# Cross-attention: rescheduled the rounding and low-part splitting of mixed contexts within the pipelined tile loop on the Scalar and Vector engines

A Trainium2 kernel in raw Bass, reviewed for correctness before it was run.

## The reference

~~~python
import numpy as np
import jax
import jax.numpy as jnp
def _softmax(x, axis=-1):
    return jax.nn.softmax(x, axis=axis)
def _gelu(x):
    return jax.nn.gelu(x, approximate=True)
def _silu(x):
    return jax.nn.silu(x)
def _sigmoid(x):
    return jax.nn.sigmoid(x)
def _layernorm(x, axis=-1, eps=1e-05):
    m = jnp.mean(x, axis=axis, keepdims=True)
    v = jnp.var(x, axis=axis, keepdims=True)
    return (x - m) / jnp.sqrt(v + eps)
def _scatter_add(tgt, idx, src, axis=0):
    return tgt.at[idx].add(src)
def _segment_sum(src, seg, n):
    return jax.ops.segment_sum(src, seg, n)
kernel_name = 'mk_perceiver_d1_seqx_r4_40e0aa'
def setup_inputs(seed: int=0):
    np.random.seed(seed)
    _w = jnp.asarray
    def _rec_inputs():
        import jax
        import jax.numpy as jnp
        _rk = jax.random.key(seed)
        x = -0.0002928 + 1 * jax.random.normal(jax.random.fold_in(_rk, 1), (64, 32, 512), jnp.float32)
        _lenS = 32 - jax.random.randint(jax.random.fold_in(_rk, 7), (64,), 0, max(1, 32 // 4) + 1, jnp.int32)
        _lenS2 = 257 - jax.random.randint(jax.random.fold_in(_rk, 8), (64,), 0, max(1, 257 // 4) + 1, jnp.int32)
        _ctx_512P = jax.random.normal(jax.random.fold_in(_rk, 11), (64, 16, 128), jnp.float32)
        _ctx_512c = jax.random.dirichlet(jax.random.fold_in(_rk, 511), 0.3 * jnp.ones((16,), jnp.float32), (64, 257))
        _ctx_512t = jnp.einsum('bsk,bkd->bsd', _ctx_512c, _ctx_512P)
        _ctx_512t = _ctx_512t * jax.lax.rsqrt(jnp.mean(jnp.square(_ctx_512t)) + 1e-12) * 0.953939
        ctx_512 = 0.000227908 + 0.99994 * (_ctx_512t + 0.3 * jax.random.normal(jax.random.fold_in(_rk, 611), (64, 257, 128), jnp.float32))
        return (x, ctx_512)
    x, ctx_512 = _rec_inputs()
    def _L0_xattn_setup():
        import jax, jax.numpy as jnp
        import numpy as np
        B, S, L = (2, 256, 256)
        DIM_Q, H, K, D_C, D_CQ, R = (512, 16, 128, 128, 384, 64)
        def _rope_tables(length, dim):
            inv = 1.0 / 10000.0 ** (jnp.arange(0, dim, 2, dtype=jnp.float32) / dim)
            f = jnp.arange(length, dtype=jnp.float32)[:, None] * inv[None, :]
            sin = jnp.repeat(jnp.sin(f), 2, axis=-1)
            cos = jnp.repeat(jnp.cos(f), 2, axis=-1)
            return (sin, cos)
        def _rotate_half(x):
            half = x.shape[-1] // 2
            return jnp.concatenate([-x[..., half:], x[..., :half]], axis=-1)
        def _apply_rope(x, sin, cos):
            return x * cos + _rotate_half(x) * sin
        key = jax.random.key(seed)
        ks = jax.random.split(key, 8)
        return {'hidden_q': jax.random.normal(ks[0], (B, S, DIM_Q), jnp.float32), 'kv_c': jax.random.normal(ks[1], (B, L, D_C), jnp.float32), 'Wq': jax.random.normal(ks[2], (H * K, DIM_Q), jnp.float32) / np.sqrt(DIM_Q).astype(np.float32), 'w_kc_q': jax.random.normal(ks[3], (H, K, D_CQ), jnp.float32) / np.sqrt(K).astype(np.float32), 'w_kc_kv': jax.random.normal(ks[4], (H, K, D_C), jnp.float32) / np.sqrt(K).astype(np.float32), 'W_qr': jax.random.normal(ks[5], (H, D_CQ, R), jnp.float32) / np.float32(np.sqrt(D_CQ) * np.sqrt(R)), 'W_kr': jax.random.normal(ks[6], (H, D_C, R), jnp.float32) / np.sqrt(D_C).astype(np.float32), 'Wo': jax.random.normal(ks[7], (DIM_Q, H * K), jnp.float32) / np.sqrt(H * K).astype(np.float32)}
    _L0_xattn_all = _L0_xattn_setup()
    _L0_xattn_in = {k: v for k, v in _L0_xattn_all.items() if k in ('Wq', 'w_kc_q', 'w_kc_kv', 'W_qr', 'W_kr', 'Wo')}
    del _L0_xattn_all
    def _L0_attn_setup():
        import jax, jax.numpy as jnp
        import numpy as np
        HIDDEN = 512
        NUM_HEADS = 16
        HEAD_DIM = HIDDEN // NUM_HEADS
        HARMONICS = 64
        def _holo_params(key, in_features, out_features, harmonics):
            kb, kp = jax.random.split(key)
            basis = jax.random.normal(kb, (harmonics, in_features), dtype=jnp.float32)
            basis = basis / jnp.linalg.norm(basis, axis=1, keepdims=True)
            phase = jax.random.normal(kp, (out_features, harmonics), dtype=jnp.float32) * 0.1
            amp = jnp.ones((out_features, harmonics), dtype=jnp.float32) / np.sqrt(harmonics).astype(np.float32)
            return (basis, phase, amp)
        def _holo_linear(x, basis, phase, amp):
            resonance = jnp.einsum('bsd,hd->bsh', x, basis)
            w = amp * jnp.cos(phase)
            return jnp.einsum('bsh,oh->bso', resonance, w)
        key = jax.random.key(seed)
        ks = jax.random.split(key, 5)
        hidden_states = jax.random.normal(ks[0], (2, 512, HIDDEN), dtype=jnp.float32)
        inp = {'hidden_states': hidden_states}
        for name, k in zip(('q', 'k', 'v', 'o'), ks[1:]):
            basis, phase, amp = _holo_params(k, HIDDEN, HIDDEN, HARMONICS)
            inp[f'basis_{name}'] = basis
            inp[f'phase_{name}'] = phase
            inp[f'amp_{name}'] = amp
        return inp
    _L0_attn_all = _L0_attn_setup()
    _L0_attn_in = {k: v for k, v in _L0_attn_all.items() if k in ('basis_q', 'phase_q', 'amp_q', 'basis_k', 'phase_k', 'amp_k', 'basis_v', 'phase_v', 'amp_v', 'basis_o', 'phase_o', 'amp_o')}
    del _L0_attn_all
    def _L0_ffn_setup():
        import jax, jax.numpy as jnp
        import numpy as np
        import math
        B, S, D = (2, 512, 512)
        P = 4
        PW = 2
        L = 2
        STD = 0.02
        EPS = 1e-05
        def _layer_norm(x, g, b):
            m = jnp.mean(x, axis=-1, keepdims=True)
            v = jnp.mean(jnp.square(x - m), axis=-1, keepdims=True)
            return (x - m) * jax.lax.rsqrt(v + EPS) * g + b
        key = jax.random.key(seed)
        ks = jax.random.split(key, 16)
        n = lambda k, shape: jax.random.normal(k, shape, dtype=jnp.float32) * STD
        inp = {'x': jax.random.normal(ks[0], (B, S, D), dtype=jnp.float32), 'amp_w': n(ks[1], (D, D)), 'amp_b': jnp.zeros((D,), jnp.float32), 'ph_w': n(ks[2], (D, D)), 'ph_b': jnp.zeros((D,), jnp.float32), 'ent_w': n(ks[3], (L, D, P * D)), 'ent_b': jnp.zeros((L, P * D), jnp.float32), 'ent_pw': n(ks[4], (L, P * D, D)), 'ent_pb': jnp.zeros((L, D), jnp.float32), 'path_w': n(ks[5], (L, PW, D, D)), 'path_b': jnp.zeros((L, PW, D), jnp.float32), 'phase': jax.random.normal(ks[6], (L, PW, D), dtype=jnp.float32), 'ln3_g': jnp.ones((L, D), jnp.float32), 'ln3_b': jnp.zeros((L, D), jnp.float32), 'ln4_g': jnp.ones((L, D), jnp.float32), 'ln4_b': jnp.zeros((L, D), jnp.float32)}
        return inp
    _L0_ffn_all = _L0_ffn_setup()
    _L0_ffn_in = {k: v for k, v in _L0_ffn_all.items() if k in ('amp_w', 'amp_b', 'ph_w', 'ph_b', 'ent_w', 'ent_b', 'ent_pw', 'ent_pb', 'path_w', 'path_b', 'phase', 'ln3_g', 'ln3_b', 'ln4_g', 'ln4_b')}
    del _L0_ffn_all
    return {'x': x, 'ctx_512': ctx_512, 'L0_xattn_Wq': _L0_xattn_in['Wq'], 'L0_xattn_w_kc_q': _L0_xattn_in['w_kc_q'], 'L0_xattn_w_kc_kv': _L0_xattn_in['w_kc_kv'], 'L0_xattn_W_qr': _L0_xattn_in['W_qr'], 'L0_xattn_W_kr': _L0_xattn_in['W_kr'], 'L0_xattn_Wo': _L0_xattn_in['Wo'], 'L0_attn_basis_q': _L0_attn_in['basis_q'], 'L0_attn_phase_q': _L0_attn_in['phase_q'], 'L0_attn_amp_q': _L0_attn_in['amp_q'], 'L0_attn_basis_k': _L0_attn_in['basis_k'], 'L0_attn_phase_k': _L0_attn_in['phase_k'], 'L0_attn_amp_k': _L0_attn_in['amp_k'], 'L0_attn_basis_v': _L0_attn_in['basis_v'], 'L0_attn_phase_v': _L0_attn_in['phase_v'], 'L0_attn_amp_v': _L0_attn_in['amp_v'], 'L0_attn_basis_o': _L0_attn_in['basis_o'], 'L0_attn_phase_o': _L0_attn_in['phase_o'], 'L0_attn_amp_o': _L0_attn_in['amp_o'], 'L0_ffn_amp_w': _L0_ffn_in['amp_w'], 'L0_ffn_amp_b': _L0_ffn_in['amp_b'], 'L0_ffn_ph_w': _L0_ffn_in['ph_w'], 'L0_ffn_ph_b': _L0_ffn_in['ph_b'], 'L0_ffn_ent_w': _L0_ffn_in['ent_w'], 'L0_ffn_ent_b': _L0_ffn_in['ent_b'], 'L0_ffn_ent_pw': _L0_ffn_in['ent_pw'], 'L0_ffn_ent_pb': _L0_ffn_in['ent_pb'], 'L0_ffn_path_w': _L0_ffn_in['path_w'], 'L0_ffn_path_b': _L0_ffn_in['path_b'], 'L0_ffn_phase': _L0_ffn_in['phase'], 'L0_ffn_ln3_g': _L0_ffn_in['ln3_g'], 'L0_ffn_ln3_b': _L0_ffn_in['ln3_b'], 'L0_ffn_ln4_g': _L0_ffn_in['ln4_g'], 'L0_ffn_ln4_b': _L0_ffn_in['ln4_b']}
def reference(x, ctx_512, L0_xattn_Wq, L0_xattn_w_kc_q, L0_xattn_w_kc_kv, L0_xattn_W_qr, L0_xattn_W_kr, L0_xattn_Wo, L0_attn_basis_q, L0_attn_phase_q, L0_attn_amp_q, L0_attn_basis_k, L0_attn_phase_k, L0_attn_amp_k, L0_attn_basis_v, L0_attn_phase_v, L0_attn_amp_v, L0_attn_basis_o, L0_attn_phase_o, L0_attn_amp_o, L0_ffn_amp_w, L0_ffn_amp_b, L0_ffn_ph_w, L0_ffn_ph_b, L0_ffn_ent_w, L0_ffn_ent_b, L0_ffn_ent_pw, L0_ffn_ent_pb, L0_ffn_path_w, L0_ffn_path_b, L0_ffn_phase, L0_ffn_ln3_g, L0_ffn_ln3_b, L0_ffn_ln4_g, L0_ffn_ln4_b):
    import jax
    import jax.numpy as jnp
    def _L0_xattn_ref(hidden_q, kv_c, Wq, w_kc_q, w_kc_kv, W_qr, W_kr, Wo):
        import jax, jax.numpy as jnp
        import numpy as np
        B, S, L = (2, 256, 256)
        DIM_Q, H, K, D_C, D_CQ, R = (512, 16, 128, 128, 384, 64)
        def _rope_tables(length, dim):
            inv = 1.0 / 10000.0 ** (jnp.arange(0, dim, 2, dtype=jnp.float32) / dim)
            f = jnp.arange(length, dtype=jnp.float32)[:, None] * inv[None, :]
            sin = jnp.repeat(jnp.sin(f), 2, axis=-1)
            cos = jnp.repeat(jnp.cos(f), 2, axis=-1)
            return (sin, cos)
        def _rotate_half(x):
            half = x.shape[-1] // 2
            return jnp.concatenate([-x[..., half:], x[..., :half]], axis=-1)
        def _apply_rope(x, sin, cos):
            return x * cos + _rotate_half(x) * sin
        Bv, Sv, _ = hidden_q.shape
        _, Lv, _ = kv_c.shape
        q_hk = (hidden_q @ Wq.T).reshape(Bv, Sv, H, K)
        q_big = jnp.einsum('bshk,hkq->bshq', q_hk, w_kc_q)
        sin_q, cos_q = _rope_tables(Sv, D_CQ)
        q_big = _apply_rope(q_big, sin_q[None, :, None, :], cos_q[None, :, None, :])
        sin_k, cos_k = _rope_tables(Lv, D_C)
        kv_r = _apply_rope(kv_c, sin_k[None], cos_k[None])
        q_r = jnp.einsum('bshq,hqr->bhsr', q_big, W_qr)
        k_r = jnp.einsum('bld,hdr->bhlr', kv_r, W_kr)
        scores = jnp.einsum('bhsr,bhlr->bhsl', q_r, k_r)
        attn = jax.nn.softmax(scores, axis=-1)
        ctx_c = jnp.einsum('bhsl,bld->bhsd', attn, kv_r)
        ctx_lat = jnp.einsum('bhsd,hkd->bhsk', ctx_c, w_kc_kv)
        ctx = ctx_lat.transpose(0, 2, 1, 3).reshape(Bv, Sv, H * K)
        return ctx @ Wo.T
    def _L0_attn_ref(hidden_states, basis_q, phase_q, amp_q, basis_k, phase_k, amp_k, basis_v, phase_v, amp_v, basis_o, phase_o, amp_o):
        import jax, jax.numpy as jnp
        import numpy as np
        HIDDEN = 512
        NUM_HEADS = 16
        HEAD_DIM = HIDDEN // NUM_HEADS
        HARMONICS = 64
        def _holo_params(key, in_features, out_features, harmonics):
            kb, kp = jax.random.split(key)
            basis = jax.random.normal(kb, (harmonics, in_features), dtype=jnp.float32)
            basis = basis / jnp.linalg.norm(basis, axis=1, keepdims=True)
            phase = jax.random.normal(kp, (out_features, harmonics), dtype=jnp.float32) * 0.1
            amp = jnp.ones((out_features, harmonics), dtype=jnp.float32) / np.sqrt(harmonics).astype(np.float32)
            return (basis, phase, amp)
        def _holo_linear(x, basis, phase, amp):
            resonance = jnp.einsum('bsd,hd->bsh', x, basis)
            w = amp * jnp.cos(phase)
            return jnp.einsum('bsh,oh->bso', resonance, w)
        bsz, seq_len, _ = hidden_states.shape
        q = _holo_linear(hidden_states, basis_q, phase_q, amp_q)
        k = _holo_linear(hidden_states, basis_k, phase_k, amp_k)
        v = _holo_linear(hidden_states, basis_v, phase_v, amp_v)
        q = q.reshape(bsz, seq_len, NUM_HEADS, HEAD_DIM).transpose(0, 2, 1, 3)
        k = k.reshape(bsz, seq_len, NUM_HEADS, HEAD_DIM).transpose(0, 2, 1, 3)
        v = v.reshape(bsz, seq_len, NUM_HEADS, HEAD_DIM).transpose(0, 2, 1, 3)
        scale = 1.0 / np.sqrt(HEAD_DIM).astype(np.float32)
        scores = jnp.einsum('bhqd,bhkd->bhqk', q, k) * scale
        attn = jax.nn.softmax(scores, axis=-1)
        out = jnp.einsum('bhqk,bhkd->bhqd', attn, v)
        out = out.transpose(0, 2, 1, 3).reshape(bsz, seq_len, HIDDEN)
        return _holo_linear(out, basis_o, phase_o, amp_o)
    def _L0_ffn_ref(x, amp_w, amp_b, ph_w, ph_b, ent_w, ent_b, ent_pw, ent_pb, path_w, path_b, phase, ln3_g, ln3_b, ln4_g, ln4_b):
        import jax, jax.numpy as jnp
        import numpy as np
        import math
        B, S, D = (2, 512, 512)
        P = 4
        PW = 2
        L = 2
        STD = 0.02
        EPS = 1e-05
        def _layer_norm(x, g, b):
            m = jnp.mean(x, axis=-1, keepdims=True)
            v = jnp.mean(jnp.square(x - m), axis=-1, keepdims=True)
            return (x - m) * jax.lax.rsqrt(v + EPS) * g + b
        amp = jax.nn.sigmoid(x @ amp_w + amp_b)
        ph = jnp.tanh(x @ ph_w + ph_b) * math.pi
        h = (jnp.cos(ph) + jnp.sin(ph)) * amp
        for l in range(L):
            e = h @ ent_w[l] + ent_b[l]
            ent = e @ ent_pw[l] + ent_pb[l]
            h = _layer_norm(h + ent, ln3_g[l], ln3_b[l])
            t = jnp.einsum('bsd,pdf->pbsf', h, path_w[l]) + path_b[l][:, None, None, :]
            mod = jnp.cos(phase[l]) + jnp.sin(phase[l])
            interf = jnp.sum(t * mod[:, None, None, :], axis=0)
            h = _layer_norm(h + interf, ln4_g[l], ln4_b[l])
        return h
    x = x + _L0_xattn_ref(_layernorm(x, axis=-1), ctx_512, L0_xattn_Wq, L0_xattn_w_kc_q, L0_xattn_w_kc_kv, L0_xattn_W_qr, L0_xattn_W_kr, L0_xattn_Wo)
    x = x + _L0_attn_ref(_layernorm(x, axis=-1), L0_attn_basis_q, L0_attn_phase_q, L0_attn_amp_q, L0_attn_basis_k, L0_attn_phase_k, L0_attn_amp_k, L0_attn_basis_v, L0_attn_phase_v, L0_attn_amp_v, L0_attn_basis_o, L0_attn_phase_o, L0_attn_amp_o)
    x = x + _L0_ffn_ref(_layernorm(x, axis=-1), L0_ffn_amp_w, L0_ffn_amp_b, L0_ffn_ph_w, L0_ffn_ph_b, L0_ffn_ent_w, L0_ffn_ent_b, L0_ffn_ent_pw, L0_ffn_ent_pb, L0_ffn_path_w, L0_ffn_path_b, L0_ffn_phase, L0_ffn_ln3_g, L0_ffn_ln3_b, L0_ffn_ln4_g, L0_ffn_ln4_b)
    return x
_drawn_inputs = setup_inputs
def setup_inputs(seed=0):
    import zlib
    import numpy as np
    out = dict(_drawn_inputs(seed))
    spreads = {'L0_attn_amp_q': (0.125, 0.6),
     'L0_attn_amp_k': (0.125, 0.583),
     'L0_attn_amp_v': (0.125, 0.2),
     'L0_attn_amp_o': (0.125, 0.2),
     'L0_ffn_amp_b': (0.0, 0.1),
     'L0_ffn_ph_b': (0.0, 0.1),
     'L0_ffn_ent_b': (0.0, 0.1),
     'L0_ffn_ent_pb': (0.0, 0.1),
     'L0_ffn_path_b': (0.0, 0.1),
     'L0_ffn_ln3_g': (1.0, 0.2),
     'L0_ffn_ln3_b': (0.0, 0.1),
     'L0_ffn_ln4_g': (1.0, 0.2),
     'L0_ffn_ln4_b': (0.0, 0.1)}
    factors = {'L0_attn_phase_q': 8.0,
     'L0_attn_phase_k': 8.0,
     'L0_attn_phase_v': 8.0,
     'L0_attn_phase_o': 8.0}
    for name, (base, spread) in spreads.items():
        noise = np.random.default_rng([zlib.crc32(name.encode()), seed]).standard_normal(out[name].shape)
        drawn = base * np.exp(spread * noise) if base else spread * noise
        out[name] = jnp.asarray(drawn.astype(out[name].dtype))
    for name, factor in factors.items():
        out[name] = (out[name] * factor).astype(out[name].dtype)
    return out
~~~

## The kernel before

This version passed the check below.

Parts that the change does not touch are left out, as marked.

~~~python
from contextlib import ExitStack
import numpy as np
import concourse.bass as bass
from concourse import mybir
ALU = mybir.AluOpType
ACT = mybir.ActivationFunctionType
F32 = mybir.dt.float32
F32R = mybir.dt.float32r
AX_X = mybir.AxisListType.X
P = 128
B, S, D = 64, 32, 512
L, DC = 257, 128
H, K = 16, 128
DQ, R = 384, 64
HARM, HD = 64, 32
FE = 2048
TILES = B * S // P
BT = P // S
CD, CQ, CF = D // P, DQ // P, FE // P
SG = 8
NSG = S // SG
HG = 4
EPS = 1e-5
PI = float(np.pi)
# ... lines 25 to 50 left out
def normalise_input(nc, x, x_t, ident, eps):
    with ExitStack() as ctx:
        sb = lambda n, s: ctx.enter_context(nc.sbuf_tensor(n, s, F32))
        sem = lambda n: ctx.enter_context(nc.semaphore(n))
# ... lines 55 to 59 left out
        flipped = ctx.enter_context(nc.psum_tensor("a_flipped", [P, 2, D], F32))
# ... lines 61 to 66 left out
        def _(sp):
            def body(i):
                for u in range(4):
                    wait(sp, normed, 4 * i + u - 3)
                    sp.dma_start(xin[:, u], x_tiles[bass.ds(4 * i + u, 1)].rearrange("t p d -> p (t d)")).then_inc(x_loaded[u], 16)
            repeat(sp, TILES // 4, body)
        @block.vector
        def _(dve):
            chain = Chain(dve, chained, 5)
            def body(i):
# ... lines 77 to 87 left out
                dve.wait_ge(normed, 4 * i + 4)
            repeat(dve, TILES // 4, body)
        @block.tensor
        def _(pe):
            def body(i):
                for u in range(4):
# ... lines 94 to 97 left out
                    last.then_inc(turned, 1)
            repeat(pe, TILES // 4, body)
        @block.scalar
        def _(act):
            def body(i):
# ... lines 103 to 109 left out
                for u in range(4):
                    act.wait_ge(turned, 4 * i + u + 1)
                    nc.scalar.activation(
                        x_t[:, :, :, bass.ds((4 * i + u) * BT, BT)].rearrange("p c s b -> p c b s"),
                        flipped[:, u % 2].rearrange("p (c b s) -> p c b s", c=CD, b=BT), ACT.Copy).then_inc(stored, 1)
            repeat(act, TILES // 4, body)
def query_path(nc, packed, rope_q, x_t, w_vo_dram, q_dram):
    with ExitStack() as ctx:
        sb = lambda n, s: ctx.enter_context(nc.sbuf_tensor(n, s, F32))
        sem = lambda n: ctx.enter_context(nc.semaphore(n))
# ... lines 120 to 128 left out
        ps = ctx.enter_context(nc.psum_tensor("b_ps", [P, 8, D], F32))
# ... lines 130 to 138 left out
        STEPS = HG * NSG
        TURNS = H // HG
        LAST = TURNS * STEPS
# ... lines 142 to 233 left out
                last.then_inc(a_done, 1)
            def product_m(n, m, hh):
                pe.wait_ge(rot_ready, n + 1)
                wait(pe, m_stored, n - 1)
                for c in range(CQ):
                    last = nc.tensor.matmul(ps[:, 2 + m % 2], w[:, hh, W_KCQ + c * P:W_KCQ + (c + 1) * P],
                                            rot[:, m % 2, c].rearrange("p s r -> p (s r)"), start=c == 0, stop=c == CQ - 1)
                last.then_inc(m_done, 1)
            def output_weight(i, hh):
                pe.wait_ge(a_stored, a_count(i, hh, NSG) - 2)
                nc.tensor.matmul(ps[:, (hh + NSG) % 2], w[:, hh, W_KV:W_KV + P], w[:, hh, W_O:W_O + D],
                                 start=True, stop=True).then_inc(a_done, 1)
            def reduce_query(n, m, i):
                hh, g = (m % STEPS) // NSG, m % NSG
                pe.wait_ge(m_stored, n + 1)
                pe.wait_ge(a_stored, a_count(i if m >= 0 else i - 1, hh, g))
                wait(pe, qr_stored, n - 1)
                for s in range(SG):
                    last = nc.tensor.matmul(ps[0:R, 4 + m % 2, s * B:(s + 1) * B], m_sb[:, m % 2, s * R:(s + 1) * R],
                                            q_sb[:, m % 2, s * B:(s + 1) * B], start=True, stop=True)
                last.then_inc(qr_done, 1)
            def carry_query(n, m):
                hh = (m % STEPS) // NSG
                pe.wait_ge(qr_stored, n + 1)
                wait(pe, qc_stored, n - 1)
                nc.tensor.matmul(ps[:, 6 + m % 2], w[0:R, hh, W_KR:W_KR + DC], qr_sb[:, m % 2],
                                 start=True, stop=True).then_inc(qc_done, 1)
            def body(i):
                first = isinstance(i, int)
                for hh, g, m in turn_steps:
                    n = STEPS * i + m
                    project_query(i, hh, g)
                    product_m(n, m, hh)
                    if g == NSG - 1:
                        output_weight(i, hh)
                    if m >= 2 or not first:
                        carry_query(n - 2, m - 2)
                    if m >= 1 or not first:
                        reduce_query(n - 1, m - 1, i)
            repeat(pe, TURNS, body)
            carry_query(LAST - 2, STEPS - 2)
            reduce_query(LAST - 1, STEPS - 1, TURNS - 1)
            carry_query(LAST - 1, STEPS - 1)
        @block.scalar
        def _(act):
            def store_qr(n, m):
                act.wait_ge(qr_done, n + 1)
                wait(act, qc_done, n - 1)
                nc.scalar.activation(qr_sb[:, m % 2], ps[0:R, 4 + m % 2], ACT.Copy).then_inc(qr_stored, 1)
            def body(i):
                first = isinstance(i, int)
                for hh, g, m in turn_steps:
                    n = STEPS * i + m
                    act.wait_ge(a_done, a_count(i, hh, g))
                    wait(act, qr_done, n - 1)
                    nc.scalar.activation(q_sb[:, m % 2], ps[:, (hh + g) % 2], ACT.Copy).then_inc(a_stored, 1)
                    if g == NSG - 1:
                        act.wait_ge(a_done, a_count(i, hh, NSG))
                        if hh >= 2 or not first:
                            act.wait_ge(w_vo_out[hh % 2], 16 * (2 * i + hh // 2))
                        nc.scalar.activation(w_vo[:, hh % 2], ps[:, (hh + NSG) % 2], ACT.Copy).then_inc(a_stored, 1)
                    if m >= 1 or not first:
                        store_qr(n - 1, m - 1)
            repeat(act, TURNS, body)
            store_qr(LAST - 1, STEPS - 1)
def cross_attention(nc, cache_t, rope_kv, x, q_dram, w_vo_dram, x1, stat, ident):
    with ExitStack() as ctx:
        sb = lambda n, s, dtype=F32: ctx.enter_context(nc.sbuf_tensor(n, s, dtype))
        pair = lambda n, s: [sb(f"{n}_{part}", s, F32R) for part in ("high", "low")]
        sem = lambda n: ctx.enter_context(nc.semaphore(n))
        CH = H // HG
        STEPS = BT * CH
        table = sb("c_table", [P, 2, L])
        raw = sb("c_raw", [P, BT, L])
        swapped = sb("c_swapped", [P, BT, L])
        part = sb("c_part", [P, 2, L])
        kv_t = sb("c_kv_t", [P, BT, L])
        kv = sb("c_kv", [P, BT, 2, P])
        kv_end = sb("c_kv_end", [1, BT, P])
        q = sb("c_q", [P, BT, H * S])
        peak = sb("c_peak", [P, 4])
        total = sb("c_total", [P, 4])
        inverse = sb("c_inverse", [P, 4])
        e = sb("c_e", [P, 4, L])
        e_t = sb("c_e_t", [P, 2, 2, H * S])
        e_t_end = sb("c_e_t_end", [1, 2, H * S])
        mixed = pair("c_mixed", [P, H, BT, S])
        w_vo = pair("c_w_vo", [P, H, D])
        w_vo_raw = sb("c_w_vo_raw", [P, 4, D])
        scratch = sb("c_scratch", [P, D])
        row_sum, neg_mean, squares = (sb(f"c_{n}", [P, 1]) for n in ("row_sum", "neg_mean", "squares"))
        sc_ps = ctx.enter_context(nc.psum_tensor("c_sc_ps", [P, 2, D], F32))
        et_ps = ctx.enter_context(nc.psum_tensor("c_et_ps", [P, 2, D], F32))
        mix_ps = ctx.enter_context(nc.psum_tensor("c_mix_ps", [P, 2, D], F32))
        out_ps = ctx.enter_context(nc.psum_tensor("c_out_ps", [P, D], F32))
        kv_ps = ctx.enter_context(nc.psum_tensor("c_kv_ps", [P, D], F32))
        table_loaded, x_loaded = sem("c_table_loaded"), sem("c_x_loaded")
        q_loaded = [sem(f"c_q_loaded{u}") for u in range(BT)]
        raw_loaded = [sem(f"c_raw_loaded{u}") for u in range(BT)]
        rotated_, kv_turned, kv_stored, pool_chained = sem("c_rotated"), sem("c_kv_turned"), sem("c_kv_stored"), sem("c_pool_chained")
        scored, peaked, exped, normed = sem("c_scored"), sem("c_peaked"), sem("c_exped"), sem("c_normed")
        turned, et_stored, mix_done, mix_stored = sem("c_turned"), sem("c_et_stored"), sem("c_mix_done"), sem("c_mix_stored")
        out_done, out_free, dve_chained = sem("c_out_done"), sem("c_out_free"), sem("c_dve_chained")
        w_vo_loaded, w_vo_rounded, w_vo_split, mix_rounded = (
            sem(f"c_{n}") for n in ("w_vo_loaded", "w_vo_rounded", "w_vo_split", "mix_rounded"))
        centred, squared, kept = sem("c_centred"), sem("c_squared"), sem("c_kept")
        CHUNKS = B * CH
        block = ctx.enter_context(nc.Block())
        q_in = q_dram.rearrange("b d h s -> b d (h s)")
        @block.sync
        def _(sp):
            sp.dma_start(table[:], rope_kv).then_inc(table_loaded, 16)
            def body(i):
                for u in range(BT):
                    b = BT * i + u
                    if isinstance(i, int):
                        wait(sp, w_vo_split, u)
                        sp.dma_start(w_vo_raw[:], w_vo_dram[:, 4 * u:4 * u + 4]).then_inc(w_vo_loaded, 16)
                    wait(sp, rotated_, b - BT + 1)
                    at = bass.ds(b, 1)
                    sp.dma_start(raw[:, u], cache_t[at].rearrange("b d l -> d (b l)")).then_inc(raw_loaded[u], 16)
                    half = DC // 2
                    for lo, hi in ((0, half), (half, 0)):
                        sp.dma_start(swapped[lo:lo + half, u], cache_t[at, hi:hi + half].rearrange("b d l -> d (b l)")).then_inc(raw_loaded[u], 16)
                    wait(sp, scored, CH * (b - BT + 1))
                    sp.dma_start(q[:, u], q_in[at].rearrange("b d x -> d (b x)")).then_inc(q_loaded[u], 16)
                    if isinstance(i, int) and u == 0:
                        sp.dma_start(x1[:], x.rearrange("(t p) d -> p t d", p=P)).then_inc(x_loaded, 16)
            repeat(sp, TILES, body)
        @block.gpsimd
        def _(pool):
            pool.wait_ge(table_loaded, 16)
            def body(i):
                for u in range(BT):
                    b = BT * i + u
                    pool.wait_ge(raw_loaded[u], 48 * (i + 1))
                    nc.gpsimd.tensor_tensor(part[:, 0], raw[:, u], table[:, 0], ALU.mult).then_inc(pool_chained, 1)
                    nc.gpsimd.tensor_tensor(part[:, 1], swapped[:, u], table[:, 1], ALU.mult).then_inc(pool_chained, 1)
                    pool.wait_ge(pool_chained, 2 * b + 2)
                    wait(pool, scored, CH * (b - BT + 1))
                    wait(pool, kv_turned, b - BT + 1)
                    nc.gpsimd.tensor_tensor(kv_t[:, u], part[:, 0], part[:, 1], ALU.add).then_inc(rotated_, 1)
                    pool.wait_ge(rotated_, b + 1)
            repeat(pool, TILES, body)
        @block.vector
        def _(dve):
            def find_peak(n, j):
                dve.wait_ge(scored, n + 1)
                wait(dve, exped, n - 3)
                nc.vector.tensor_reduce(peak[:, j % 4:j % 4 + 1], sc_ps[:, j % 2, 0:L], AX_X, ALU.max,
                                        negate=True).then_inc(peaked, 1)
            def normalise(n, j):
                k = j % 4
                dve.wait_ge(exped, n + 1)
                nc.vector.reciprocal(inverse[:, k:k + 1], total[:, k:k + 1]).then_inc(dve_chained, 1)
                dve.wait_ge(dve_chained, n + 1)
                nc.vector.tensor_scalar(e[:, k], e[:, k], inverse[:, k:k + 1], None, ALU.mult).then_inc(normed, 1)
            def store_mixed(t, u):
                dve.wait_ge(mix_rounded, BT * t + u + 1)
                low_part(nc, mixed[1][:, :, u], mix_ps[:, u % 2].rearrange("p (h s) -> p h s", h=H), mixed[0][:, :, u]).then_inc(mix_stored, 1)
            def add_out(t):
                dve.wait_ge(out_done, t + 1)
                row = x1[:, bass.ds(t, 1)].rearrange("p t d -> p (t d)")
                nc.vector.scalar_tensor_tensor(row, out_ps[:], 1.0, row, ALU.mult, ALU.add, accum_out=row_sum[:]).then_inc(out_free, 1)
                dve.wait_ge(out_free, t + 2)
                nc.vector.tensor_scalar(neg_mean[:], row_sum[:], -1.0 / D, None, ALU.mult).then_inc(centred, 1)
            def keep_moments(t):
                dve.wait_ge(squared, t + 1)
                nc.vector.tensor_copy(stat[:, 0, bass.ds(t, 1)], neg_mean[:])
                nc.vector.tensor_copy(stat[:, 1, bass.ds(t, 1)], squares[:]).then_inc(kept, 1)
            def body(i):
                first = isinstance(i, int)
                for j in range(STEPS):
                    n = STEPS * i + j
                    find_peak(n, j)
                    if j or not first:
                        normalise(n - 1, j - 1)
                    if j in stores:
                        back, u = stores[j]
                        if not (first and back):
                            store_mixed(i - back, u)
                    if j == 13 and not first:
                        add_out(i - 1)
                    if j == 15 and not first:
                        keep_moments(i - 1)
            stores = {13: (0, 0), 14: (0, 1), 1: (1, 2), 5: (1, 3)}
            dve.wait_ge(x_loaded, 16)
            dve.sem_inc(out_free, 1)
            dve.sem_inc(kept, 1)
            for k in range(H // 4):
                dve.wait_ge(w_vo_rounded, k + 1)
                low_part(nc, w_vo[1][:, 4 * k:4 * k + 4], w_vo_raw[:], w_vo[0][:, 4 * k:4 * k + 4]).then_inc(w_vo_split, 1)
            repeat(dve, TILES, body)
            normalise(CHUNKS - 1, STEPS - 1)
            store_mixed(TILES - 1, BT - 2)
            store_mixed(TILES - 1, BT - 1)
            add_out(TILES - 1)
            keep_moments(TILES - 1)
        @block.scalar
        def _(act):
            def exponential(n, j):
                k = j % 4
                act.wait_ge(peaked, n + 1)
                wait(act, turned, n - 3)
                nc.scalar.activation(e[:, k], sc_ps[:, j % 2, 0:L], ACT.Exp, bias=peak[:, k:k + 1],
                                     accum_out=total[:, k:k + 1]).then_inc(exped, 1)
            def store_turned(n, b, j):
                u, c = (j // CH) % 2, j % CH
                act.wait_ge(turned, n + 1)
                if c == 0:
                    wait(act, mix_done, b - 1)
                nc.scalar.activation(e_t[:, u, :, c * P:(c + 1) * P], et_ps[:, j % 2, 0:2 * P].rearrange("p (k x) -> p k x", k=2), ACT.Copy)
                nc.scalar.activation(e_t_end[:, u, c * P:(c + 1) * P], et_ps[0:1, j % 2, 2 * P:3 * P], ACT.Copy).then_inc(et_stored, 1)
            def square_row(t):
                act.wait_ge(centred, t + 1)
                act.wait_ge(kept, t + 1)
                row = x1[:, bass.ds(t, 1)].rearrange("p t d -> p (t d)")
                nc.scalar.activation(scratch[:], row, ACT.Square, bias=neg_mean[:], accum_out=squares[:]).then_inc(squared, 1)
            def store_kv(b, u):
                act.wait_ge(kv_turned, b + 1)
                wait(act, mix_done, b - BT + 1)
                nc.scalar.activation(kv[:, u], kv_ps[:, 0:2 * P].rearrange("p (k x) -> p k x", k=2), ACT.Copy)
                nc.scalar.activation(kv_end[:, u], kv_ps[0:1, 2 * P:3 * P], ACT.Copy).then_inc(kv_stored, 1)
            def round_mixed(t, u):
                act.wait_ge(mix_done, BT * t + u + 1)
                if u == 0:
                    wait(act, out_done, t)
                nc.scalar.activation(mixed[0][:, :, u], mix_ps[:, u % 2].rearrange("p (h s) -> p h s", h=H), ACT.Copy).then_inc(mix_rounded, 1)
            for k in range(H // 4):
                act.wait_ge(w_vo_loaded, 16 * (k + 1))
                nc.scalar.activation(w_vo[0][:, 4 * k:4 * k + 4], w_vo_raw[:], ACT.Copy).then_inc(w_vo_rounded, 1)
            def body(i):
                first = isinstance(i, int)
                for j in range(STEPS):
                    n, u = STEPS * i + j, j // CH
                    exponential(n, j)
                    if j >= 2 or not first:
                        store_turned(n - 2, BT * i + (j - 2) // CH, (j - 2) % STEPS)
                    if j % CH == 1:
                        store_kv(BT * i + u, u)
                    if j in rounds:
                        back, u = rounds[j]
                        if not (first and back):
                            round_mixed(i - back, u)
                    if j == 14 and not first:
                        square_row(i - 1)
            rounds = {12: (0, 0), 13: (0, 1), 15: (0, 2), 3: (1, 3)}
            repeat(act, TILES, body)
            store_turned(CHUNKS - 2, B - 1, STEPS - 2)
            store_turned(CHUNKS - 1, B - 1, STEPS - 1)
            round_mixed(TILES - 1, BT - 1)
            square_row(TILES - 1)
        @block.tensor
        def _(pe):
            def score(n, b, t, j):
                u, c = j // CH, j % CH
                if c == 0:
                    pe.wait_ge(q_loaded[u], 16 * (t + 1))
                    pe.wait_ge(rotated_, b + 1)
                wait(pe, exped, n - 1)
                nc.tensor.matmul(sc_ps[:, j % 2, 0:L], q[:, u, c * P:(c + 1) * P], kv_t[:, u],
                                 start=True, stop=True).then_inc(scored, 1)
            def turn_kv(b, u):
                pe.wait_ge(rotated_, b + 1)
                wait(pe, kv_stored, b)
                for k in range(2):
                    nc.tensor.transpose(kv_ps[:, k * P:(k + 1) * P], kv_t[:, u, k * P:(k + 1) * P], ident[:])
                nc.tensor.transpose(kv_ps[0:1, 2 * P:3 * P], kv_t[:, u, 2 * P:L], ident[:]).then_inc(kv_turned, 1)
            def turn_weights(n, j):
                pe.wait_ge(normed, n + 1)
                wait(pe, et_stored, n - 1)
                for k in range(2):
                    nc.tensor.transpose(et_ps[:, j % 2, k * P:(k + 1) * P], e[:, j % 4, k * P:(k + 1) * P], ident[:])
                nc.tensor.transpose(et_ps[0:1, j % 2, 2 * P:3 * P], e[:, j % 4, 2 * P:L], ident[:]).then_inc(turned, 1)
            def mix(b, u):
                pe.wait_ge(et_stored, CH * (b + 1))
                pe.wait_ge(kv_stored, b + 1)
                wait(pe, mix_stored, b - 1)
                out = mix_ps[:, u % 2]
                for k in range(2):
                    nc.tensor.matmul(out, kv[:, u, k], e_t[:, u % 2, k], start=k == 0, stop=False)
                nc.tensor.matmul(out, kv_end[:, u], e_t_end[:, u % 2], start=False, stop=True).then_inc(mix_done, 1)
            def project(t, heads):
                if heads[0] == 0:
                    pe.wait_ge(w_vo_split, H // 4)
                    pe.wait_ge(mix_stored, BT * (t + 1))
                    pe.wait_ge(out_free, t + 1)
                for h in heads:
                    last = multiply_parts(nc, out_ps[:], [a[:, h].rearrange("p b s -> p (b s)") for a in mixed],
                                          [w[:, h] for w in w_vo], h == 0, h == H - 1)
                if heads[-1] == H - 1:
                    last.then_inc(out_done, 1)
            shares = {5: range(0, 3), 7: range(3, 6), 8: range(6, 9), 9: range(9, 12), 11: range(12, H)}
            def body(i, first=False, final=False):
                for j in range(STEPS):
                    n, u = STEPS * i + j, j // CH
                    if not (final and j >= STEPS - 2):
                        ahead = (j + 2) % STEPS
                        t = i + (j + 2) // STEPS
                        score(n + 2, BT * t + ahead // CH, t, ahead)
                    if j % CH == 0:
                        turn_kv(BT * i + u, u)
                    if j in shares and not first:
                        project(i - 1, shares[j])
                    if j % CH == 2 and (j > CH or not first):
                        mix(BT * i + u - 1, (u - 1) % BT)
                    if j or not first:
                        turn_weights(n - 1, (j - 1) % STEPS)
            score(0, 0, 0, 0)
            score(1, 0, 0, 1)
            body(0, first=True)
            with pe.Fori(1, TILES - 1) as i:
                body(i)
            body(TILES - 1, final=True)
            turn_weights(CHUNKS - 1, STEPS - 1)
            mix(B - 1, BT - 1)
            project(TILES - 1, range(H))
def root_deviations(nc, stat, eps, name):
    with nc.semaphore(f"{name}_rooted") as rooted, nc.semaphore(f"{name}_inverted") as inverted, nc.Block() as block:
        @block.scalar
        def _(act):
            nc.scalar.activation(stat[:, 1], stat[:, 1], ACT.Sqrt, bias=eps[:], scale=1.0 / D).then_inc(rooted, 1)
        @block.vector
        def _(dve):
            dve.wait_ge(rooted, 1)
            nc.vector.reciprocal(stat[:, 1], stat[:, 1]).then_inc(inverted, 1)
            dve.wait_ge(inverted, 1)
MAGIC = 1.5 * 2.0 ** 23
TURN_HI = 6.28125
TURN_LO = 2 * PI - TURN_HI
def head_of(hh):
    chunk, k = divmod(hh, HG)
    return 8 * (chunk // 2) + 2 * k + chunk % 2
def holo_weights(nc, amp_nat, phase_nat, basis_t, basis_o, amp_o, phase_o, half_pi, basis, score_w, value_w, out_w):
    with ExitStack() as ctx:
        sb = lambda n, s: ctx.enter_context(nc.sbuf_tensor(n, s, F32))
        sem = lambda n: ctx.enter_context(nc.semaphore(n))
        NAT, OUT = CD * 3 * HARM, D
        amp = sb("h_amp", [P, NAT + OUT])
        phase = sb("h_phase", [P, NAT + OUT])
        turns = sb("h_turns", [P, NAT + OUT])
        bo = sb("h_bo", [P, CD, HARM])
        ps = ctx.enter_context(nc.psum_tensor("h_ps", [P, 8, 512], F32))
        loaded, cleared, stepped, cosined, weighed, multiplied, kept = (
            sem(f"h_{n}") for n in ("loaded", "cleared", "stepped", "cosined", "weighed", "multiplied", "kept"))
        block = ctx.enter_context(nc.Block())
        @block.sync
        def _(sp):
            sp.dma_start(phase[:, 0:NAT], phase_nat.rearrange("p t i -> p (t i)")).then_inc(loaded, 16)
            sp.wait_ge(cleared, 1)
            sp.dma_start(phase[0:HARM, NAT:], phase_o).then_inc(loaded, 16)
            sp.dma_start(amp[:, 0:NAT], amp_nat.rearrange("p t i -> p (t i)")).then_inc(loaded, 16)
            sp.wait_ge(cleared, 2)
            sp.dma_start(amp[0:HARM, NAT:], amp_o).then_inc(loaded, 16)
            sp.dma_start(bo[:], basis_o).then_inc(loaded, 16)
            sp.dma_start(basis[:], basis_t).then_inc(loaded, 16)
            sp.wait_ge(loaded, 96)
        @block.vector
        def _(dve):
            nc.vector.memset(phase[:, NAT:], 0.0).then_inc(cleared, 1)
            nc.vector.memset(amp[:, NAT:], 0.0).then_inc(cleared, 1)
            dve.wait_ge(loaded, 96)
            dve.wait_ge(cleared, 2)
            steps = (
                lambda: nc.vector.tensor_scalar(turns[:], phase[:], 1.0 / (2 * PI), MAGIC, ALU.mult, ALU.add),
                lambda: nc.vector.tensor_scalar(turns[:], turns[:], MAGIC, None, ALU.subtract),
                lambda: nc.vector.scalar_tensor_tensor(phase[:], turns[:], -TURN_HI, phase[:], ALU.mult, ALU.add),
                lambda: nc.vector.scalar_tensor_tensor(phase[:], turns[:], -TURN_LO, phase[:], ALU.mult, ALU.add),
            )
            for n, step in enumerate(steps):
                step().then_inc(stepped, 1)
                dve.wait_ge(stepped, n + 1)
            dve.wait_ge(cosined, 2)
            nc.vector.tensor_tensor(amp[:], amp[:], phase[:], ALU.mult).then_inc(weighed, 1)
            dve.wait_ge(weighed, 1)
            nc.vector.tensor_copy(out_w[:], amp[0:HARM, NAT:])
            dve.wait_ge(multiplied, 1)
            nc.vector.tensor_scalar(score_w[:].rearrange("p (t r) j -> p r t j", r=4),
                                    ps[0:HARM, 0:4, 0:4 * HARM].rearrange("p r (t j) -> p r t j", t=4),
                                    float(np.float32(1.0) / np.sqrt(np.float32(HD))), None, ALU.mult).then_inc(kept, 1)
            dve.wait_ge(kept, 1)
        @block.scalar
        def _(act):
            act.wait_ge(stepped, 4)
            nc.scalar.activation(phase[:], phase[:], ACT.Abs).then_inc(cosined, 1)
            act.wait_ge(cosined, 1)
            nc.scalar.activation(phase[:], phase[:], ACT.Sin, bias=half_pi[:], scale=-1.0).then_inc(cosined, 1)
            act.wait_ge(multiplied, 2)
            places = value_w[HARM:2 * HARM].rearrange("p (c cp k kp) j -> p c cp k kp j", c=2, cp=2, k=2)
            for r in range(4):
                for c in range(2):
                    nc.scalar.activation(places[:, c, r % 2, :, r // 2],
                                         ps[HARM:2 * HARM, 4 + r, c * 2 * HARM:(c + 1) * 2 * HARM].rearrange("p (k j) -> p k j", k=2), ACT.Copy)
        @block.tensor
        def _(pe):
            pe.wait_ge(weighed, 1)
            weights = amp[:, 0:NAT].rearrange("p (t w i) -> p t w i", t=CD, w=3)
            def rows(h):
                return slice(h % 4 * HD, h % 4 * HD + HD), h // 4
            for h in range(16):
                at, t = rows(h)
                last = nc.tensor.matmul(ps[0:HARM, h % 4, t * HARM:(t + 1) * HARM], weights[at, t, 0], weights[at, t, 1],
                                        start=True, stop=True)
            last.then_inc(multiplied, 1)
            for hh in range(16):
                h, c, k = head_of(hh), hh // 8, hh % 4 // 2
                at, t = rows(h)
                last = nc.tensor.matmul(ps[HARM:2 * HARM, 4 + h % 4, (2 * c + k) * HARM:(2 * c + k + 1) * HARM], weights[at, t, 2], bo[at, t],
                                        start=True, stop=True)
            last.then_inc(multiplied, 1)
def self_attention(nc, x1, stat, basis, score_w, value_w, out_w, ident):
    with ExitStack() as ctx:
        sb = lambda n, s: ctx.enter_context(nc.sbuf_tensor(n, s, F32))
        sem = lambda n: ctx.enter_context(nc.semaphore(n))
        HH = 16
        xn = sb("d_xn", [P, 2, D])
        xn_t = sb("d_xn_t", [P, CD, P])
        reduced = sb("d_reduced", [P, 2, 2, P])
        u_sb = sb("d_u", [P, 2, BT, HG, S])
        shifted = sb("d_shifted", [P, 2, HH, S])
        e = sb("d_e", [P, 2, HH, S])
        peak, total, inverse = (sb(f"d_{n}", [P, 2, HH]) for n in ("peak", "total", "inverse"))
        e_t = sb("d_e_t", [P, HH, P])
        z_sb = sb("d_z", [P, HH, HARM])
        ro_sb = sb("d_ro", [HARM, P])
        scratch = sb("d_scratch", [P, D])
        row_sum, neg_mean, squares = (sb(f"d_{n}", [P, 1]) for n in ("row_sum", "neg_mean", "squares"))
        ps = ctx.enter_context(nc.psum_tensor("d_ps", [P, 8, D], F32))
        T_BANK, R_BANK, U_BANK, S_BANK, P_BANK, Z_BANK = 0, 1, 2, 4, 5, 6
        fetched, normed, turned, turned_out = sem("d_fetched"), sem("d_normed"), sem("d_turned"), sem("d_turned_out")
        reduced_done, reduced_out = sem("d_reduced_done"), sem("d_reduced_out")
        u_done, u_out_a, u_out_d = sem("d_u_done"), sem("d_u_out_a"), sem("d_u_out_d")
        scored, peaked, shifted_out, exped, summed, inverted, weighed = (
            sem(f"d_{n}") for n in ("scored", "peaked", "shifted_out", "exped", "summed", "inverted", "weighed"))
        e_turned, e_out_a, e_out_d = sem("d_e_turned"), sem("d_e_out_a"), sem("d_e_out_d")
        z_done, z_out_a, z_out_d = sem("d_z_done"), sem("d_z_out_a"), sem("d_z_out_d")
# ... lines 670 to 672 left out
        TURNS = TILES // 2
# ... lines 674 to 694 left out
        def _(pe):
# ... lines 696 to 776 left out
            with pe.Fori(1, TURNS) as i:
                step(2 * i, 0)
                step(2 * i + 1, 1)
            step(TILES, 0, last=True)
        @block.vector
        def _(dve):
# ... lines 783 to 821 left out
            with dve.Fori(1, TURNS) as i:
                step(2 * i, 0)
                step(2 * i + 1, 1)
            step(TILES, 0, last=True)
        @block.scalar
        def _(act):
# ... lines 828 to 860 left out
            with act.Fori(1, TURNS) as i:
                step(2 * i, 0)
                step(2 * i + 1, 1)
            step(TILES, 0, last=True)
def fold_weights(nc, ent_in, ent_out, path, columns, rows, half_pi, ident, folded, bias, out_norm):
    LAYERS, PW, QUARTERS = 2, 2, 4
    PB, PH = LAYERS, LAYERS + LAYERS * PW
    with ExitStack() as ctx:
        sb = lambda n, s: ctx.enter_context(nc.sbuf_tensor(n, s, F32))
        sem = lambda n: ctx.enter_context(nc.semaphore(n))
        NR = LAYERS + 2 * LAYERS * PW + 2
# ... lines 872 to 880 left out
        ps = ctx.enter_context(nc.psum_tensor("f_ps", [P, CD, D], F32))
        bias_ps = ctx.enter_context(nc.psum_tensor("f_bias_ps", [P, D], F32))
# ... lines 883 to 888 left out
        KQ = CF // QUARTERS
        GAIN, OFFSET, ENT_B = 0, 4 * CD, 8 * CD
        MODS = slice(PH, PH + LAYERS * PW)
# ... lines 892 to 1013 left out
def feed_forward(nc, x2, stat, gate_w, gate_b, folded, bias, out_norm, eps, half_pi, ident, out):
    with ExitStack() as ctx:
        sb = lambda n, s, dtype=F32: ctx.enter_context(nc.sbuf_tensor(n, s, dtype))
        pair = lambda n, s: [sb(f"{n}_{part}", s, F32R) for part in ("high", "low")]
        sem = lambda n: ctx.enter_context(nc.semaphore(n))
        G, STEPS = 4, 4
        UNITS, TURNS = G * STEPS, TILES // G
        T = G * P
# ... lines 1022 to 1032 left out
        turn_ps = ctx.enter_context(nc.psum_tensor("e_turn_ps", [P, 2, D], F32))
        mm_ps = ctx.enter_context(nc.psum_tensor("e_mm_ps", [P, 4, D], F32))
# ... lines 1035 to 1045 left out
        MM = UNITS - G
# ... lines 1047 to 1076 left out
        RING = 2 * CD + UNITS
# ... lines 1078 to 1233 left out
def perceiver_block(nc, x, cache_t, packed, rope_q, rope_kv, amp_nat, phase_nat, basis_t, basis_o, amp_o, phase_o,
                    ent_in, ent_out, path, columns, rows, gate_w, gate_b, out):
    q_dram = nc.dram_tensor("carried_queries", (B, DC, H, S), F32, kind="Internal").ap()
    w_vo_dram = nc.dram_tensor("output_weights", (P, H, D), F32, kind="Internal").ap()
    with ExitStack() as ctx:
        sb = lambda n, s: ctx.enter_context(nc.sbuf_tensor(n, s, F32))
        ident = sb("ident", [P, P])
        stat = sb("stat", [P, 2, TILES])
        eps = sb("eps", [P, 1])
        half_pi = sb("half_pi", [P, 1])
        ready = ctx.enter_context(nc.semaphore("ident_ready"))
# ... lines 1245 to 1254 left out
        with nc.sbuf_tensor("x_t", [P, CD, S, B], F32) as x_t:
            normalise_input(nc, x, x_t, ident, eps)
            query_path(nc, packed, rope_q, x_t, w_vo_dram, q_dram)
        x1 = sb("x1", [P, TILES, D])
        cross_attention(nc, cache_t, rope_kv, x, q_dram, w_vo_dram, x1, stat, ident)
        root_deviations(nc, stat, eps, "x1")
        with ExitStack() as scope:
            basis, score_w, value_w, out_w = (scope.enter_context(nc.sbuf_tensor(n, shape, F32)) for n, shape in (
# ... lines 1263 to 1266 left out
        folded = [ctx.enter_context(nc.sbuf_tensor(f"folded_{part}", [P, 4, CD, D], F32R)) for part in ("high", "low")]
# ... lines 1268 to 1276 left out
def kernel(**inputs):
# ... lines 1278 to 1320 left out
    args = [nc.dram_tensor(name, a.shape, mybir.dt.from_np(a.dtype), kind="ExternalInput").ap() for name, a in arrays.items()]
    out = nc.dram_tensor("out", (B * S, D), F32, kind="ExternalOutput").ap()
# ... lines 1323 to 1326 left out
~~~

## The change

The change moves the steps at which ScalarE rounds each batch's mixed context out of `mix_ps` and VectorE computes its low part. The moves are meant to leave a wider gap between a matmul group and its rounding (third and fourth batches) or between a rounding and its split (first and second), so that neither queue sits waiting on the other. The rounding of the third batch now falls in the next tile's first step. A matching call is added after the Scalar engine's loop for the last tile.

~~~diff
--- before.py
+++ after.py
@@ -415,9 +415,9 @@
                     if j == 13 and not first:
                         add_out(i - 1)
                     if j == 15 and not first:
                         keep_moments(i - 1)
-            stores = {13: (0, 0), 14: (0, 1), 1: (1, 2), 5: (1, 3)}
+            stores = {14: (0, 0), 15: (0, 1), 2: (1, 2), 5: (1, 3)}
             dve.wait_ge(x_loaded, 16)
             dve.sem_inc(out_free, 1)
             dve.sem_inc(kept, 1)
             for k in range(H // 4):
@@ -476,12 +476,13 @@
                         if not (first and back):
                             round_mixed(i - back, u)
                     if j == 14 and not first:
                         square_row(i - 1)
-            rounds = {12: (0, 0), 13: (0, 1), 15: (0, 2), 3: (1, 3)}
+            rounds = {12: (0, 0), 13: (0, 1), 0: (1, 2), 4: (1, 3)}
             repeat(act, TILES, body)
             store_turned(CHUNKS - 2, B - 1, STEPS - 2)
             store_turned(CHUNKS - 1, B - 1, STEPS - 1)
+            round_mixed(TILES - 1, BT - 2)
             round_mixed(TILES - 1, BT - 1)
             square_row(TILES - 1)
         @block.tensor
         def _(pe):
~~~

## The check

The check is the build for the chip, then a run in the instruction-level simulator with its race detector on. The run must end, and the outputs must be finite and agree with the reference within bounds. The ways it can end:

A. it passes
B. a data race: two accesses to the same memory (SBUF, PSUM or DRAM) that nothing orders, a PSUM bank conflict among them
C. a semaphore race: a wait that different increments can meet, or an increment or clear that is not ordered with a wait and can change what the wait sees
D. deadlock or hang: instructions wait on each other for ever, whether the build finds the cycle, the simulator stops, or the run times out
E. NaN or inf turns up in an output or on the way
F. wrong values: finite, but they differ from the reference by more than the check allows
G. a read of memory that was never written or still holds another tile's data, or an access out of bounds
H. the build refuses the kernel: no space, an operand or instruction that the hardware rules do not allow, or a check of the builder such as low-precision accumulation
I. the chip stops the program with an error

## The review, before the run

Constants: `CH` = 4, `BT` = 4, `STEPS` = 16, `TILES` = 16, so there are 256 chunks and 64 batches. Only the entries in `stores` and `rounds` change, plus one call in the tail. The risks are deadlock, miscounted semaphores, and lost ordering on `mix_ps` and `mixed`.

**Counts and order.** For a steady tile i, ScalarE rounds (i-1,2) at step 0, (i-1,3) at step 4, (i,0) at 12 and (i,1) at 13. `mix_rounded` therefore reaches 4i-1, 4i, 4i+1, 4i+2 in batch order. VectorE stores at steps 2, 5, 14 and 15 in the same order, and each waits on `BT * t + u + 1`, the matching value. In tile 0, `if not (first and back)` leaves two rounds and two stores. Fifteen looped tiles give 60 of each. The tails add two rounds, with the new `round_mixed(TILES - 1, BT - 2)`, and the two stores already there. Both totals are 64.

**Deadlock.** Take this order for round j: VectorE step j needs ScalarE and TensorE no later than j-1. ScalarE step j may need VectorE j and TensorE j-1. TensorE step j may need both at j. The existing chain fits: `find_peak` uses a score issued at TensorE step j-2, `normalise(n - 1)` uses the exponential of step j-1, and `score(n + 2, ...)` waits for `exped` n+1. The moved edges:
- ScalarE 12 needs mix(4i) at TensorE 6 and `out_done` i at TensorE 11.
- ScalarE 13 needs mix(4i+1) at TensorE 10.
- ScalarE 0 needs mix(4i-2) at TensorE 14 of the previous tile. ScalarE 4 needs mix(4i-1) at TensorE 2.
- VectorE 14, 15, 2 and 5 need ScalarE 12, 13, 0 and 4.
- mix(4i+2) at TensorE 14 needs `mix_stored` 4i+1, now given at VectorE 14. It was 13, so the slack is tighter.
- mix(4i-1) at TensorE 2 needs 4i-2, from VectorE 15 of the previous tile.
- mix(4i) at TensorE 6 needs 4i-1, from VectorE 2. mix(4i+1) at TensorE 10 needs 4i, from VectorE 5.
- `project` at TensorE 5 needs `mix_stored` 4i, from VectorE 5.

The least trusted place is TensorE 14 against VectorE 14. That store sits behind `find_peak(16i+14)`, scored at TensorE 12, and `normalise(16i+13)`, whose exponential is at ScalarE 13 and needs `turned` only to 16i+10, from TensorE 10. Neither waits for TensorE 14, so there is no cycle.

**Tail.** TensorE runs `turn_weights(255)`, then `mix(63)`, which needs `mix_stored` 62 from VectorE 15 of the last tile. ScalarE does both `store_turned` calls before its two rounds. VectorE does `normalise(255)` first, which frees `turn_weights(255)`. `round_mixed(15, 2)` needs `mix_done` 63, from TensorE 14 of the last body. `project(15)` then sees `mix_stored` 64 and `out_free` 16 (one seed plus fifteen).

**PSUM.** Each `mix_ps` half is one 2 KiB bank. The Trainium skill's PSUM page says two engines on one bank and quadrant at once collide, reads included. ScalarE's read precedes VectorE's through `mix_rounded`. `wait(pe, mix_stored, b - 1)` holds the next writer of that bank until both are done. Any overlap between batches u and u+1 is on different banks.

**`mixed` reuse.** `round_mixed` waits `out_done` t at u == 0, and u = 1..3 follow on the same queue, across the tile boundary too. VectorE's writes of `mixed[1]` inherit that order through `mix_rounded`. `project` waits for all four stores, which also cover ScalarE's writes.

**Neighbours.** `e_t` is guarded by `mix_done` b-1 at c == 0, and `kv` by `mix_done` b-3. Both are reached at earlier TensorE steps. `add_out` at 13, `square_row` at 14 and `keep_moments` at 15 keep their order, and none uses the moved semaphores.

**Numerics and build.** Operands, shapes, dtypes and allocations are the same. Only `i - 1` offsets already in use appear in the loop expressions. No new read of unwritten memory arises, since every round waits on its `mix_done`.

Chances: A 94%, B 2%, C 0.5%, D 2%, E 0.3%, F 0.5%, G 0.3%, H 0.3%, I 0.1%.

Forecast: A

## The result

The version passed the check.

## An earlier try

An earlier version of this change deadlocked:

~~~text
DeadlockException: Deadlock detected!
simulate(): machine quiescent with 10 timeline(s) still parked — deadlock:
  core 0 I-2823: parked on SemWait { wait: SyncWait { sync_type: semaphore, id: 160, ant_name: Some("c_mix_rounded"), wait_mode: sem_ge_imm, wait_value: Some(64), wait_reg: None }, receive_overhead_ns: 7 }
  core 0 I-2825: parked on DeviceAcquire { device: Engine { engine: DVE, component: WAIT_STAGE }, role: OTHER, parts: DeviceParts { mask: 65535, mode: 0 } }
  core 0 I-2827: parked on DeviceAcquire { device: Engine { engine: DVE, component: WAIT_STAGE }, role: OTHER, parts: DeviceParts { mask: 65535, mode: 0 } }
  core 0 I-2829: parked on DeviceAcquire { device: Engine { engine: DVE, component: WAIT_STAGE }, role: OTHER, parts: DeviceParts { mask: 65535, mode: 0 } }
  core 0 I-2830: parked on DeviceAcquire { device: Engine { engine: DVE, component: WAIT_STAGE }, role: OTHER, parts: DeviceParts { mask: 65535, mode: 0 } }
  core 0 I-3159: parked on SemWait { wait: SyncWait { sync_type: semaphore, id: 161, ant_name: Some("c_centred"), wait_mode: sem_ge_imm, wait_value: Some(16), wait_reg: None }, receive_overhead_ns: 4 }
[cut]
~~~

From that version to this one:

~~~diff
--- before.py
+++ after.py
@@ -475,18 +475,19 @@
                         back, u = rounds[j]
                         if not (first and back):
                             round_mixed(i - back, u)
                     if j == 14 and not first:
                         square_row(i - 1)
             rounds = {12: (0, 0), 13: (0, 1), 0: (1, 2), 4: (1, 3)}
             repeat(act, TILES, body)
             store_turned(CHUNKS - 2, B - 1, STEPS - 2)
             store_turned(CHUNKS - 1, B - 1, STEPS - 1)
+            round_mixed(TILES - 1, BT - 2)
             round_mixed(TILES - 1, BT - 1)
             square_row(TILES - 1)
         @block.tensor
         def _(pe):
             def score(n, b, t, j):
                 u, c = j // CH, j % CH
                 if c == 0:
                     pe.wait_ge(q_loaded[u], 16 * (t + 1))
                     pe.wait_ge(rotated_, b + 1)
~~~

## Which parts matter

Each of these was run through the same check:

- the change without its part at lines 419 to 419 (from `stores = {13: (0, 0), 14: (0, 1), 1: (1, 2), 5: (1, 3)}`) of the kernel before: passed the check
- the change without its part at lines 480 to 480 (from `rounds = {12: (0, 0), 13: (0, 1), 15: (0, 2), 3: (1, 3)}`) of the kernel before: failed with a data race ("PsumBankConflict: PSUM bank conflict (core 0): Activation READ(c_mix_ps) and the earlier DVE READ(c_mix_ps) both use PSUM bank 4, partitions 0-31, and nothing orders them: the earlier instruction is DVE instruction #1191 and engine Activation is only synchronized with DVE instructions through #1190. Two engines may not access one 2048-byte PSUM bank within the same 32-partition quadrant at the same time, reads included and whether or not their bytes overlap (here partitions 0-127 on DVE and 0-127 on Activation): the bank is one single-ported RAM per part")
- the change without its part at lines 484 to 484 (from `round_mixed(TILES - 1, BT - 1)`) of the kernel before: deadlocked ("DeadlockException: Deadlock detected! / simulate(): machine quiescent with 10 timeline(s) still parked — deadlock: /   core 0 I-2823: parked on SemWait { wait: SyncWait { sync_type: semaphore, id: 160, ant_name: Some("c_mix_rounded"), wait_mode: sem_ge_imm, wait_value: Some(64), wait_reg: None }, receive_overhead_ns: 7 }")

## Why

**The move of the rounds and the tail call are one change.** The loop `body` rounds three batches per tile plus one from the tile before under the old `rounds`. The new one rounds two plus two. With 16 tiles, the old loop performs 63 rounds and leaves (15,3). The new loop skips two in tile 0 through `if not (first and back)`, performs 62, and leaves (15,2) and (15,3). The tail must name exactly what is left. Two runs show both sides of this.

- **Tail call missing, with the new `rounds`.** This is the earlier try, and the same cut was also run separately. After the loop `mix_rounded` is 62, and the single tail round of (15,3) brings it to 63. On VectorE, `store_mixed(TILES - 1, BT - 2)` waits for 63, so by the code the rounding of the wrong batch releases it. The next call, `store_mixed(TILES - 1, BT - 1)`, waits for 64, as printed: `wait_value: Some(64)`. ScalarE is already past its last round and has only `square_row` left. No instruction is left to make the 64th increment, so this is a missing increment and not a cycle of waits. The later `add_out` on VectorE never runs, so `square_row`, parked on `c_centred` at 16, stays there.
- **Tail call present, with the old `rounds`.** The loop rounds (15,2) at step 15 and the tail rounds it again. That second round waits only for `mix_done` 63, which already holds. On VectorE, `store_mixed(TILES - 1, BT - 2)` needs `mix_rounded` 63, reads the same half, and may run beside it. The tool reports a conflict of two reads of `c_mix_ps` on bank 4. Counting two banks each for `sc_ps` and `et_ps` from bank 0, bank 4 is half 0, and `u % 2` is 0 for u = 2. Just before that store, VectorE's tail runs the `tensor_scalar` of `normalise(255)`. ScalarE is ordered after that one through `turned`. This fits "synchronized with DVE instructions through #1190"; the instruction numbers themselves are not counted out here.

**Ordering on `mix_ps` in the final version.** `mix_rounded` now counts once per batch, in batch order, so `dve.wait_ge(mix_rounded, BT * t + u + 1)` puts ScalarE's read before VectorE's read of the same batch. `wait(pe, mix_stored, b - 1)` holds the matmul of batch b until batch b-2, in the same half, has been stored. ScalarE's read of batch b follows `mix_done` b+1, so the old VectorE read of that half is behind it as well.

**`mixed` reuse.** `wait(act, out_done, t)` at u == 0 comes before the first overwrite in each tile. The other three rounds follow on the same queue, including the two now in the next tile's steps 0 and 4, which precede the next u == 0 at step 12. `project(i - 1, ...)` starts at step 5 and waits for `mix_stored` 4i, which comes from VectorE step 5.

**Queue order.** At VectorE step 14, `find_peak` and `normalise` come before the store. They need scores from TensorE 12 and an exponential from ScalarE 13, and that exponential waits for `turned` up to TensorE 10 and for a peak from VectorE 13. The ScalarE 12 work ahead of it on its queue needs TensorE no later than step 11, and the store itself needs the rounding at ScalarE 12. `mix` at TensorE 14 can therefore wait for this store without a cycle.

**`stores`.** With the old `stores` left in place the check passes. Its moves are not needed to pass this check beside the new `rounds`; they only shift where VectorE does the work.

**Not settled.** No timing is shown, so whether the schedule is faster is open. Apart from the old `stores` and the old `rounds`, other placements were not run, so the remaining slack is not measured.

## On a chip

The pass does not show whether the new spacing saves time on a chip; nothing shown measures it. The Trainium skill's PSUM page says two engines on one bank and quadrant at the same time collide even when both only read, so for `mix_ps` chip safety rests on the `mix_done`, `mix_rounded` and `mix_stored` waits in the code rather than on the step numbers. Agreement of the float32r rounding with the chip rests on nothing shown.

## The review in hindsight

The forecast of A was right. The deciding step was the count of rounds and stores, "Both totals are 64", with the new tail call as one of the last two rounds. The cuts confirm that this count was a place where the change could break, in both directions: one round too few stopped the machine, and one too many raced on a bank.

The review named "TensorE 14 against VectorE 14" as least trusted and found no cycle there, which the pass bears out. The cut that restores the old `stores` puts that store one step earlier, so it does not test that place. Both failing cuts were about matching the loop's rounds to the tail's. The review did close the tail, but it did not say that the `rounds` table and the tail calls must change together, or that a surplus round would race instead of merely miscounting.

## What to carry to other kernels

When work is moved across the edge of a pipelined loop, recount which items the loop leaves undone and check that the drain code performs exactly those, once each. One too few can leave a consumer waiting for an increment that no instruction will make. It can also first let an earlier consumer pass on another item's increment. One too many can read a PSUM bank that another engine is already reading, and the Trainium skill's PSUM page counts reads against reads as a collision.
